# A change to a kernel

A Trainium2 kernel in raw Bass. Each change is traced through the code before it is run; then its result is given, and at the end why.

## The inputs

From the reference program:

~~~python
kernel_name = 'mk_vit_tower_d1_tok_img1024_r4_3bfeac'
~~~

The reference program's inputs, by name, type and shape:

~~~text
x: float32 [16, 4, 128, 256]
L0_tok_w1: float32 [32, 128]
L0_tok_b1: float32 [32]
L0_tok_w2: float32 [512, 32]
L0_tok_b2: float32 [512]
L0_attn_W_qkv: float32 [768, 256]
L0_attn_b_qkv: float32 [768]
L0_attn_W_o: float32 [256, 256]
L0_attn_b_o: float32 [256]
L0_ffn_gate_w: float32 [64, 256]
L0_ffn_gate_bias: float32 [64]
L0_ffn_eg_w: float32 [64, 128, 256]
L0_ffn_eu_w: float32 [64, 128, 256]
L0_ffn_ed_w: float32 [64, 256, 128]
L0_ffn_sg_w: float32 [256, 256]
L0_ffn_su_w: float32 [256, 256]
L0_ffn_sd_w: float32 [256, 256]
~~~

## The kernel

This version passes the check below. Parts that the changes do not touch are left out, as marked.

~~~python
import concourse.bass as bass
from concourse import mybir
from contextlib import ExitStack
F32 = mybir.dt.float32
BF16 = mybir.dt.bfloat16
I32 = mybir.dt.int32
ALU = mybir.AluOpType
ACT = mybir.ActivationFunctionType
AX = mybir.AxisListType.X
SP, PE, POOL = mybir.EngineType.SP, mybir.EngineType.PE, mybir.EngineType.Pool
SCALAR, VECTOR = mybir.EngineType.Activation, mybir.EngineType.DVE
P = 128
NB = 16
NG = 4
D = 256
KT = D // P
TOKENS = NB * P
HID = 32
HEADS, HD = 16, 16
GH = 4
NGRP = HEADS // GH
E, INTER, TOPK = 64, 128, 6
EG, TOPG = 8, 4
EPS = 1e-5
BIG = 3.0e38
# ... lines 26 to 33 stand in the diff
NT = TURNS * U
# ... lines 35 to 46 stand in the diff
def wait(eng, sem, n):
    if not isinstance(n, int) or n > 0:
# ... lines 49 to 56 stand in the diff
        def psum(name):
            return ctx.enter_context(nc.psum_tensor(name, [P, 512], F32))
        def sem(name):
            return ctx.enter_context(nc.semaphore(name))
        const_sb = sb("const_sb", [P, C_COLS])
        def c(name, rows=P):
            at, n = C_AT[name]
            return const_sb[0:rows, at:at + n]
        ident = c("ident")
        ident_b = sb("ident_b", [P, P], BF16)
        causal_b = sb("causal_b", [P, GH, P], BF16)
# ... lines 68 to 74 stand in the diff
        b2_sb = sb("b2_sb", [P, NG])
        wqkv_sb = sb("wqkv_sb", [P, KT, 3 * D])
# ... lines 77 to 92 left out
        h_all = sb("h_all", [P, NB, D])
# ... lines 94 to 104 left out
        prob = sb("prob", [P, 2, GH, P])
        probt = sb("probt", [P, 2, GH, P])
        ot_sb = sb("ot_sb", [P, NGRP, P])
# ... lines 108 to 114 stand in the diff
        gmx = sb("gmx", [P, EG + TOPG])
        gmx8 = sb("gmx8", [P, 8])
# ... lines 117 to 119 left out
        top8 = sb("top8", [P, 8])
        topr = sb("topr", [P, E + 2])
# ... lines 122 to 128 stand in the diff
        wraw = sb("wraw", [P, TOPK])
        wjunk = sb("wjunk", [P, TOPK, E])
        slot_ix = sb("slot_ix", [P, 2, TOPK], I32)
# ... lines 132 to 143 stand in the diff
        slot_i = sb("slot_i", [1, NTAB + U], I32)
# ... lines 145 to 163 stand in the diff
        s = {}
        def S(name):
            if name not in s:
                s[name] = sem(name)
            return s[name]
        weights_in = {name: S(f"{name}_in") for name in ("w1", "b1", "w2", "b2", "wqkv", "bqkv", "wo", "bo", "gbias",
# ... lines 170 to 176 stand in the diff
                     "prob_transposed", "probt_ready", "pv_done", "ot_ready", "ot_turned", "c2_chain", "o_ready",
                     "o_transposed", "ont_ready", "bias_added", "proj_done", "ln_chain", "x2_ready",
# ... lines 179 to 200 stand in the diff
                step(b, b % 2)
            with eng.Fori(2, 6) as i:
                for par in range(2):
# ... lines 204 to 210 left out
        def has(b, lo=0, hi=NB - 1):
            return not isinstance(b, int) or lo <= b <= hi
        def tile_loop(eng, engine, step, first, drain):
            for t in range(first, U):
                step(0, t, t, False)
            last = eng.value_load(last_turn[0:1, 0:1], min_val=0, max_val=TURNS - 1)
            with eng.Fori(1, TURNS) as i:
                with eng.If(i < last + 1):
                    for q in range(U):
                        step(i, q, U * i + q, False)
            for q in range(drain):
                step(last + 1, q, U * last + (U + q), True)
            return last
        def loaded(src, engine, most):
            why = "the table's making bounds it for any counts"
            _, vals = nc.values_load_multi_w_load_instructions(src, engines=[engine], min_val=0, max_val=max(most),
# ... lines 227 to 236 stand in the diff
                sp.dma_start(x_sb[:, j, :, :], x[j].rearrange("g c d -> c g d")).then_inc(x_in[j], 16)
                if j == 0:
# ... lines 239 to 242 left out
            sp.dma_start(const_sb[:], const).then_inc(const_in, 16)
# ... lines 244 to 246 left out
            sp.dma_start(bo_sb[:], bo.to_broadcast([P, D])).then_inc(weights_in["bo"], 16)
            for j in range(1, 4):
                sp.dma_start(x_sb[:, 4 * j:4 * j + 4, :, :].rearrange("p b g d -> p (b g) d"),
                             x[4 * j:4 * j + 4].rearrange("b g c d -> c (b g) d")).then_inc(x_in[3 + j], 16)
            sp.dma_start(gbias_sb[:], gbias.to_broadcast([P, E])).then_inc(weights_in["gbias"], 16)
# ... lines 252 to 297 stand in the diff
                if has(v):
                    pool.wait_ge(S("ln1_done"), v + 1)
                    hb = h_all[:, ds(v, 1), :].rearrange("p a d -> p (a d)")
                    nc.gpsimd.tensor_tensor(hb, hb, bo_sb[:], ALU.add).then_inc(S("bias_added"), 1)
                if has(d):
                    pool.wait_ge(S("row_ready"), d + 1)
                    pool.sem_inc(S("pool_step"), 1)
                    for k in range(TOPK):
# ... lines 306 to 312 stand in the diff
                    for m in range(2):
                        nc.gpsimd.tensor_tensor(
                            kmask[:, par, 8 * m:8 * m + 8, :],
                            kt[:, par, m, :].unsqueeze(1).to_broadcast([P, 8, P]),
# ... lines 317 to 333 stand in the diff
            def sum_image(b):
                act.wait_ge(x_in[min(b, 3 + b // 4)], 16)
                if summed[0]:
                    act.wait_ge(S("sum_act"), summed[0])
                summed[0] += 1
                nc.scalar.activation(junk, x_sb[:, b, :, :].rearrange("p g d -> p (g d)"), ACT.Identity,
                                     accum_out=xsum[:, b:b + 1]).then_inc(S("sum_act"), 1)
            def mixing_tanh(part):
                lo, hi = PARTS[part]
                act.wait_ge(S("tok_hid"), 2 * part + 1)
# ... lines 344 to 354 left out
            def shared_tanh(j):
                for m in range(2):
                    act.wait_ge(S("gu_done"), 4 * j + m + 1)
                    wait(act, S("sh_chain"), 2 * (j - 1) + m + 1)
                    nc.scalar.activation(sth[:, m, :], psG[m][:], ACT.Tanh, scale=0.5).then_inc(S("gu_tanh"), 1)
            def step(b, par):
# ... lines 361 to 440 left out
                    mixing_tanh(1)
# ... lines 442 to 453 stand in the diff
                u = t + 1
                if not tail:
                    act.wait_ge(S("xt_done"), u + 1)
                    wait(act, S("up_done"), u - 1)
                    nc.scalar.copy(xt[:, (q + 1) % 2].rearrange("p a k -> p (a k)"),
                                   psT[(q + 1) % 2][:, 0:D]).then_inc(S("xt_ready"), 1)
                if has(t, 0, NT) and not tail:
                    act.wait_ge(S("up_done"), t + 1)
                    wait(act, S("h_ready"), t - 1)
                    nc.scalar.activation(silu[:, q % 2, :], psS[q % 2][:, 0:INTER], ACT.Silu).then_inc(
                        S("silu_done"), 1)
                if has(t - 1, 0, NT):
                    act.wait_ge(S("h_turned"), t)
# ... lines 467 to 477 stand in the diff
            def link(ins, chain, base, count):
# ... lines 479 to 481 left out
            def start(chain):
# ... lines 483 to 490 stand in the diff
            nc.vector.memset(nt_f[:, 0:1], 1.0)
# ... lines 492 to 495 left out
            def sum_image(b):
                dve.wait_ge(x_in[min(b, 3 + b // 4)], 16)
                nc.vector.reduce_sum(xsum[:, b:b + 1], x_sb[:, b, :, :].rearrange("p g d -> p (g d)"),
                                     axis=AX).then_inc(S("sum_dve"), 1)
            def lk(ins):
                link(ins, "tok_chain", 0, tok)
            def hidden(part):
                lo, hi = PARTS[part]
                n, at = hi - lo, psC if part else psA
# ... lines 505 to 510 left out
                nc.vector.tensor_tensor(g[2], g[0], g[1], ALU.mult).then_inc(S("tok_hid"), 1)
# ... lines 512 to 515 left out
                        nc.vector.tensor_copy(causal_b[:, k, :], c("causal"))
                    nc.vector.tensor_copy(before_b[:], c("before"))
                    nc.vector.tensor_copy(upto_b[:], c("upto", E)).then_inc(S("consts_ready"), 1)
# ... lines 519 to 546 left out
            def image(t, img):
                return t[:, ds(img, 1), :].rearrange("p a d -> p (a d)")
# ... lines 549 to 563 left out
                def done(ins):
                    ins.then_inc(S("ln_chain"), 1)
# ... lines 566 to 587 left out
            def apply(src, dst, which):
                return nc.vector.tensor_scalar(dst, src, mv[:, which, 0:1], rs[:, 1, which:which + 1],
                                               ALU.subtract, ALU.mult)
# ... lines 591 to 613 left out
            def route(d, q, k):
# ... lines 615 to 625 left out
                def done(ins):
                    ins.then_inc(S("g_chain"), 1)
                if k == 1:
                    done(nc.vector.tensor_reduce(gmx[:, 0:EG], score[:].rearrange("p (g e) -> p g e", g=EG),
                                                 axis=AX, op=ALU.max))
# ... lines 631 to 644 left out
                elif k == 8:
                    nc.vector.tensor_scalar(sel_b[:, q, :], topr[:, 0:E], -BIG, None, ALU.is_equal).then_inc(
                        S("sel_ready"), 1)
                    done(nc.vector.reduce_sum(tsum[:], top8[:, 2:8], axis=AX))
                elif k == 9:
                    done(nc.vector.tensor_scalar(tsum[:], tsum[:], 1e-8, None, ALU.add))
# ... lines 651 to 658 stand in the diff
                if k == 0:
# ... lines 660 to 666 stand in the diff
                    nc.vector.tensor_tensor(key[:], key0[:], sel_b[:, q, :], ALU.mult).then_inc(S("d_chain"), 1)
                elif k == 2:
                    dve.wait_ge(S("d_chain"), 2)
                    nc.vector.max(key8[:], key[:]).then_inc(S("d_chain"), 1)
# ... lines 671 to 677 stand in the diff
                            out=wjunk[:, n, :], in0=key[:], scalar=key8[:, n:n + 1], in1=masked[:, q, 0:E],
# ... lines 679 to 686 stand in the diff
                    nc.vector.scalar_tensor_tensor(out=sth[:, m, :], in0=sth[:, m, :], scalar=1.0, in1=psG[m][:],
                                                   op0=ALU.add, op1=ALU.mult).then_inc(S("sh_mul"), 1)
            def shared_mul(j):
                for m in range(2):
# ... lines 691 to 693 left out
                    nc.vector.scalar_tensor_tensor(out=sht[:, j % 2, m, :], in0=sth[:, m, :], scalar=0.5,
                                                   in1=psU[m][:], op0=ALU.mult, op1=ALU.mult).then_inc(
# ... lines 696 to 700 left out
                    nc.vector.tensor_tensor(hb, hb, psD[n % 2][:, 0:D], ALU.add).then_inc(S("h2_ready"), 1)
            def step(b, par):
                a, v, cc, d, e, q = b + 3, b + 1, b - 1, b - 2, b - 3, 1 - par
# ... lines 704 to 777 left out
                at = ln[0]
# ... lines 779 to 781 left out
                at = ln[0]
# ... lines 783 to 791 left out
                if has(a):
                    dve.wait_ge(S("ln_chain"), at + ROOT + 1)
                    wait(dve, S("xn_transposed"), a - 1)
                    apply(image(h_all, a), xn[:, q, :], 0).then_inc(S("ln1_done"), 1)
# ... lines 796 to 802 stand in the diff
                    shared_gate(0)
                    shared_mul(0)
                if isinstance(b, int) and b == NB + 2:
                    shared_out(0)
            dve.wait_ge(weights_in["bqkv"], 16)
            nc.vector.tensor_copy(bv_wide[:], bqkv_sb[:, 4:6].unsqueeze(2).to_broadcast([P, KT, P])).then_inc(
                S("bv_spread"), 1)
            for n in range(2):
# ... lines 811 to 813 left out
                dve.wait_ge(S("mix_chain"), NG)
                nc.vector.bn_stats(st[:, n, :], image(h_all, n)).then_inc(S("ln_chain"), 1)
# ... lines 816 to 820 left out
            for n in range(2):
                dve.wait_ge(S("ln_chain"), 4 + ROOT + 1)
                apply(image(h_all, n), xn[:, n, :], n).then_inc(S("ln1_done"), 1)
            dve.wait_ge(weights_in["bo"], 16)
            dve.wait_ge(S("bv_projected"), 1)
            nc.vector.tensor_tensor(bo_sb[:], bo_sb[:], psC[:, 0:D], ALU.add).then_inc(S("bias_joined"), 1)
            image_loop(dve, step, -1, NB + 2)
            tn = [0]
# ... lines 829 to 841 stand in the diff
            nc.vector.tensor_scalar(past[:], c("tile", E), cum[:, 0:1], None, ALU.is_ge).then_inc(S("t_rows"), 1)
            dve.wait_ge(S("t_past"), 1)
# ... lines 844 to 854 stand in the diff
            lt(nc.vector.tensor_copy(tabf[:, 1:NTAB + 1], rank))
            nc.vector.tensor_single_scalar(tab_i[:, :, 1], rank_i[:], RING - 1, ALU.bitwise_and)
            lt(nc.vector.tensor_single_scalar(slot_i[:, 2:NTAB + 2], rank_i[:], RING - 1, ALU.bitwise_and))
            nc.vector.tensor_tensor(tab_i[:, :, 3], tabf[:, 1:NTAB + 1], tabf[:, 0:NTAB],
                                    ALU.not_equal).then_inc(S("tab_ready"), 1)
            lt(nc.vector.tensor_scalar(live[:], psX[0:1, 0:NTAB:U][:, 0:TURNS + 1], float(E), None, ALU.is_lt))
            lt(nc.vector.reduce_sum(live[:, 0:1], live[:, 0:TURNS], axis=AX))
            nc.vector.tensor_scalar(last_turn[:], live[:, 0:1], -1.0, None, ALU.add).then_inc(S("tab_ready"), 1)
            nc.vector.tensor_copy(turn_slots[:, :, 0:U],
                                  slot_i[:, 0:(TURNS + 1) * U].rearrange("p (t u) -> p t u", u=U))
# ... lines 865 to 874 stand in the diff
                shared_mul(j)
                shared_out(j)
# ... lines 877 to 910 stand in the diff
                return nc.tensor.matmul(*a, **k)
            def both(dst, lhs, rhs):
                for k in range(KT):
                    last = mm(dst, lhs(k), rhs(k), start=k == 0, stop=k == KT - 1)
                return last
            def mixing_in(part):
                lo, hi = PARTS[part]
                n, at = hi - lo, psC if part else psA
# ... lines 919 to 921 left out
                mm(at[0:HID, 0:n], w1_sb[:], xsum[:, lo:hi], start=True, stop=True).then_inc(S("tok_h"), 1)
            def mixing_out(part):
                lo, hi = PARTS[part]
                n, at = hi - lo, psC if part else psA
                pe.wait_ge(weights_in["w2"], 16)
                pe.wait_ge(S("tok_hid"), 2 * part + 2)
                for g in range(NG):
                    last = mm(at[:, g * n:(g + 1) * n], w2_sb[:, g, :], gel[:, 4, lo:hi], start=True, stop=True)
# ... lines 930 to 953 left out
            FIRST_CHUNK = {(NB, 1): 0, (NB, 3): 1, (NB + 1, 1): 2, (NB + 1, 2): 3, (NB + 2, 1): 4}
# ... lines 955 to 960 left out
            def step(b, par):
# ... lines 962 to 975 left out
                def turn(g):
# ... lines 977 to 979 left out
                    for j in range(GH):
                        last = nc.tensor.transpose(psT[sp][:, j * P:(j + 1) * P], prob[:, sp, j, :], ident)
                    last.then_inc(S("prob_transposed"), 1)
                def pv(g):
# ... lines 984 to 988 left out
                    for j in range(GH):
                        last = mm(psO[32 * j:32 * j + 32, g * P:(g + 1) * P], vaug[:, par, GH * g + j, :],
                                  probt[:, sp, j, :], start=True, stop=True)
                    last.then_inc(S("pv_done"), 1)
                def two(dst, src, done):
                    for k in range(KT):
                        last = nc.tensor.transpose(dst[:, k * P:(k + 1) * P], src[:, k * P:(k + 1) * P], ident)
                    last.then_inc(S(done), 1)
                def project(which):
                    for m in which:
                        last = both(psA[:, m * P:(m + 1) * P], lambda k: wqkv_sb[:, k, m * P:(m + 1) * P],
                                    lambda k: xnt[:, par, k, :])
                    last.then_inc(S("qk_done"), 1)
                if has(b):
                    turn(0)
# ... lines 1004 to 1010 stand in the diff
                    for g in range(NGRP):
                        last = nc.tensor.transpose(psX[:, g * P:(g + 1) * P], ot_sb[:, g, :], ident)
                    last.then_inc(S("ot_turned"), 1)
# ... lines 1014 to 1020 left out
                if has(b):
                    turn(1)
                    scores(b, 3, par)
                shared_between(b, 0)
# ... lines 1025 to 1031 stand in the diff
                    two(psA, xn[:, par, :], "xn_transposed")
                if has(cc):
                    pe.wait_ge(S("o_ready"), cc + 1)
# ... lines 1035 to 1069 left out
                    project((0, 1))
                if isinstance(b, int) and b == 0:
# ... lines 1072 to 1091 stand in the diff
                        shared_down(j)
# ... lines 1093 to 1099 stand in the diff
                u = t + 1
                if not tail:
                    uq = (q + 1) % U
                    pe.wait_ge(xt_in[uq], 16 * (i + (q + 1) // U) + 16)
                    wait(pe, S("xt_ready"), u - 1)
                    for k in range(KT):
                        last = nc.tensor.transpose(psT[uq % 2][:, k * P:(k + 1) * P],
                                                   xring[:, uq, k * P:(k + 1) * P], ident)
                    last.then_inc(S("xt_done"), 1)
# ... lines 1109 to 1123 left out
                    nc.tensor.transpose(ps[4 + vq][:, 0:P], hm[:, vq, :], ident).then_inc(S("h_turned"), 1)
# ... lines 1125 to 1134 left out
def kernel(x, L0_tok_w1, L0_tok_b1, L0_tok_w2, L0_tok_b2, L0_attn_W_qkv, L0_attn_b_qkv, L0_attn_W_o, L0_attn_b_o,
# ... lines 1136 to 1144 left out
    def put(name, v):
        at, n = C_AT[name]
        const[:, at:at + n] = v
    p = np.arange(P)
    put("ident", np.eye(P))
# ... lines 1150 to 1164 stand in the diff
    bqkv = np.asarray(L0_attn_b_qkv)
# ... lines 1166 to 1181 left out
~~~

## The check

Each version is built for the chip and then run in the instruction-level simulator with its race detector on. The run must end, and the outputs must be finite and agree with the reference within bounds. A version can fail by a data race, a semaphore race, a deadlock, NaN or inf, wrong values, a read of memory that it has not written, or a refusal by the build. The simulator fills memory that was never written with NaN and refuses most reads of bytes that still belong to an earlier tile.

## Change 1, to the kernel above

~~~diff
--- before.py
+++ after.py
@@ -26,8 +26,8 @@
 NEG = -1.0e30
 REGION = TOKENS + P
 SLOTS = E * REGION
-ROW = D + 2 * TOPK + 1
-W_AT, S_AT, ID_AT = D, D + TOPK, D + 2 * TOPK
+ROW = D + 2
+W_AT, TO_AT = D, D + 1
 NTILES = (TOKENS * TOPK - E) // P + E
 U = 12
 TURNS = -(-NTILES // U)
@@ -35,12 +35,15 @@
 SLOTS_AT = -(-(U + 2) // 4) * 4
 NTAB = NT + 2
 RING = 8
-NACC = 3
+NY = 4
+NFIN = 10
+DEAD = 20
+NOWHERE = 1 << 30
 WCOLS = KT * 2 * INTER + D
 _at = 0
 C_AT = {}
-for _name, _n in (("ident", P), ("causal", P), ("before", P), ("head", 8), ("ebase", E), ("ids", NB),
-                  ("pad", ROW), ("upto", E), ("tile", NTAB), ("part", 1)):
+for _name, _n in (("ident", P), ("causal", P), ("before", P), ("head", 8), ("ebase", E),
+                  ("dest", NB * TOPK), ("spill", 1 + NY), ("upto", E), ("tile", NTAB)):
     C_AT[_name] = (_at, _n)
     _at += _n
 C_COLS = _at
@@ -49,8 +52,8 @@
         eng.wait_ge(sem, n)
 def build(nc, x, w1t, b1, w2t, b2, wqkv, bqkv, wo, bo, gate, gbias, sgu, sd, wexp, const, out):
     ds = bass.ds
-    slots_dram = nc.dram_tensor("slot_rows", (SLOTS + P, ROW), F32, kind="Internal").ap()
-    acc_dram = [nc.dram_tensor(f"acc{a}", (TOKENS + P, D), F32, kind="Internal").ap() for a in range(NACC)]
+    slots_dram = nc.dram_tensor("slot_rows", (SLOTS + DEAD * P, ROW), F32, kind="Internal").ap()
+    y_dram = nc.dram_tensor("y_rows", (TOKENS * TOPK + NY * P, D), F32, kind="Internal").ap()
     with ExitStack() as ctx:
         def sb(name, shape, dt=F32):
             return ctx.enter_context(nc.sbuf_tensor(name, shape, dt))
@@ -68,7 +71,6 @@
         before_b = sb("before_b", [P, P], BF16)
         ones_b = sb("ones_b", [P, P], BF16)
         upto_b = sb("upto_b", [E, E], BF16)
-        ones_f = sb("ones_f", [P, P])
         w1_sb = sb("w1_sb", [P, HID])
         b1_sb = sb("b1_sb", [HID, 1])
         w2_sb = sb("w2_sb", [HID, NG, P])
@@ -108,7 +110,7 @@
         rden = sb("rden", [P, HEADS])
         o_sb = sb("o_sb", [P, D])
         ont = sb("ont", [P, KT, P])
-        row = sb("row", [P, 2, ROW])
+        row = sb("row", [P, 2, TOPK, ROW])
         x2t = sb("x2t", [P, KT, P])
         gth = sb("gth", [P, E])
         score = sb("score", [P, E])
@@ -122,7 +124,7 @@
         tsum = sb("tsum", [P, 1])
         tinv = sb("tinv", [P, 2])
         sel_b = sb("sel_b", [P, 2, E], BF16)
-        selsum = sb("selsum", [P, E], BF16)
+        selsum = sb("selsum", [P, E + 1], BF16)
         key0 = sb("key0", [P, E])
         key = sb("key", [P, E])
         key8 = sb("key8", [P, 8])
@@ -132,12 +134,13 @@
         late = x_sb[:, :, 2:4, :].rearrange("p b g d -> p b (g d)")
         sth, sht = late[:, 0:2, :], late[:, 2:6, :].rearrange("p (t m) n -> p t m n", t=2)
         cnt_i = sb("cnt_i", [E, 2], I32)
-        nt_f = sb("nt_f", [E, 3])
+        n_f = sb("n_f", [E, 1])
+        n_first = sb("n_first", [1, 1])
+        nt_f = sb("nt_f", [E, 4])
         nt_b = sb("nt_b", [E, 1], BF16)
         cum = sb("cum", [E, 1])
         past = sb("past", [E, NTAB])
-        pad_ix = sb("pad_ix", [1, E], I32)
-        tab = sb("tab", [1, 4, NTAB])
+        tab = sb("tab", [1, 5, NTAB])
         tabf = sb("tabf", [1, NTAB + 1])
         tab_i = sb("tab_i", [1, NTAB, 4], I32)
         rank_i = sb("rank_i", [1, NTAB], I32)
@@ -145,19 +148,16 @@
         turn_slots = sb("turn_slots", [1, TURNS + 1, SLOTS_AT], I32)
         live = sb("live", [1, TURNS + 1])
         last_turn = sb("last_turn", [1, 1], I32)
-        myslot = sb("myslot", [P, NTAB])
         wring = sb("wring", [P, RING, WCOLS])
         free = kmask[:].rearrange("p t h k -> p (t h k)")
         xring = free[:, 0:U * ROW].rearrange("p (r n) -> p r n", n=ROW)
-        y = free[:, U * ROW:U * ROW + NACC * D].rearrange("p (a n) -> p a n", n=D)
+        y = sb("y", [P, NY, D])
+        pads = sb("pads", [P, 1 + NY, ROW])
         spare = wring[:].rearrange("p r n -> p (r n)")
-        junk, zeros = spare[:, 0:NG * D], spare[:, NG * D:NG * D + 1024]
+        junk = spare[:, 0:NG * D]
         flat = x_sb[:].rearrange("p b g d -> p (b g d)")
         xt = prob[:, :, 0:KT, :]
         silu, hm, ht = probt[:, :, 0, :], probt[:, :, 1, :], probt[:, :, 2, :]
-        wtile = sb("wtile", [P, U, 1])
-        token_ix = sb("token_ix", [P, U, 1], I32)
-        wtj = sb("wtj", [P, U, TOPK])
         ps = [psum(f"ps{i}") for i in range(8)]
         psS, psT, psO, psA, psX, psC = ps[0:2], ps[2:4], ps[4], ps[5], ps[6], ps[7]
         psG, psU, psD = ps[0:2], ps[2:4], ps[4:6]
@@ -170,7 +170,7 @@
                                                          "gate", "sgu", "sd")}
         const_in = S("const_in")
         x_in = [S(f"x_in{i}") for i in range(7)]
-        for name in ("consts_ready", "zeros_ready", "sum_act", "sum_dve", "tok_chain", "tok_hid", "tok_tanh",
+        for name in ("consts_ready", "sum_act", "sum_dve", "tok_chain", "tok_hid", "tok_tanh",
                      "tok_h", "bv_spread", "bv_projected", "bias_joined", "tok_w", "tok_shift", "tok_exp",
                      "mix_chain", "ln1_done", "xn_transposed", "xnt_ready", "qk_done", "q_ready", "k_ready",
                      "kmask_ready", "v_done", "v_ready", "scores_done", "max_done", "nmax_ready", "exp_done",
@@ -179,22 +179,19 @@
                      "x2_transposed", "x2t_ready", "gate_done", "gate_tanh", "g_chain", "score_read", "sel_ready",
                      "pos_done", "key_read", "d_chain", "pool_step", "gu_done", "gu_tanh", "sh_chain", "sh_mul",
                      "shared_done", "h2_ready", "row_ready", "t_chain", "t_count", "t_cum", "t_past", "t_rows",
-                     "t_rowf", "t_bcast", "tab_ready", "pad_ready", "myslot_ready", "xt_done", "xt_ready",
-                     "up_done", "silu_done", "h_ready", "h_turned", "ht_ready", "down_done", "wt_done", "y_ready",
-                     "fin_chain", "fin_ready"):
+                     "tab_ready", "xt_done", "xt_ready",
+                     "up_done", "silu_done", "h_ready", "h_turned", "ht_ready", "down_done", "pads_zero", "pads_ready", "y_ready",
+                     "fin_sum", "fin_ready"):
             S(name)
         scattered = [S(f"scattered{i}") for i in range(2)]
-        acc_zero = S("acc_zero")
-        padded = [S(f"padded{k}") for k in range(2)]
+        padded = S("padded")
         w_in = [S(f"w_in{q}") for q in range(U)]
         xt_in = [S(f"xt_in{q}") for q in range(U)]
-        added = [S(f"added{a}") for a in range(NACC)]
+        y_out = [S(f"y_out{a}") for a in range(NY)]
         stored = S("stored")
-        FIN = 2
-        CH = FIN * D
-        fin_in = [S(f"fin_in{j}") for j in range(NB // FIN)]
-        NCH = TOKENS * D // P // CH
-        fin_sb = flat[:, 0:NACC * TOKENS * D // P].rearrange("p (i a n) -> p i a n", a=NACC, n=CH)
+        fin_in = [S(f"fin_in{j}") for j in range(NFIN)]
+        fin_sb = flat[:, 0:NFIN * TOPK * D].rearrange("p (i k n) -> p i k n", k=TOPK, n=D)
+        fin_sum = prob[:, :, 0:KT, :].rearrange("p t a k -> p t (a k)")
         block = ctx.enter_context(nc.Block())
         def image_loop(eng, step, first, last):
             for b in range(first, 4):
@@ -227,10 +224,6 @@
                                                                skip_runtime_bounds_check_because=why)
             return [nc.s_assert_within(v, 0, m, skip_runtime_bounds_check_because=why)
                     for v, m in zip(vals, most)]
-        SP_PADS = 36
-        def pad_rows(eng, engine, e):
-            for at in loaded(pad_ix[0:1, e:e + 4], engine, (SLOTS - P,) * 4):
-                eng.dma_start(slots_dram[ds(at, P), :], c("pad")).then_inc(padded[engine == SCALAR], 16)
         @block.sync
         def _(sp):
             for j in range(4):
@@ -252,46 +245,42 @@
             sp.dma_start(gate_sb[:], gate).then_inc(weights_in["gate"], 16)
             sp.dma_start(sgu_sb[:], sgu).then_inc(weights_in["sgu"], 16)
             sp.dma_start(sd_sb[:], sd).then_inc(weights_in["sd"], 16)
-            sp.wait_ge(const_in, 16)
-            sp.wait_ge(S("zeros_ready"), 1)
-            for a in range(NACC):
-                for j in range(4):
-                    sp.dma_start(acc_dram[a][j * 512:(j + 1) * 512, :].rearrange("(p n) d -> p (n d)", p=P),
-                                 zeros).then_inc(acc_zero, 16)
-                sp.dma_start(acc_dram[a][TOKENS:TOKENS + P, :], zeros[:, 0:D]).then_inc(acc_zero, 16)
-            sp.dma_start(slots_dram[SLOTS:SLOTS + P, :], c("pad")).then_inc(acc_zero, 16)
-            sp.wait_ge(S("pad_ready"), 1)
-            for e in range(0, SP_PADS, 4):
-                pad_rows(sp, SP, e)
-            sp.wait_ge(padded[0], 16 * SP_PADS)
-            sp.wait_ge(padded[1], 16 * (E - SP_PADS))
-            sp.wait_ge(acc_zero, 16 * (NACC * 5 + 1))
+            sp.wait_ge(S("pads_ready"), 1)
+            sp.dma_start(slots_dram[0:SLOTS, :].rearrange("(e r) n -> r e n", e=E)[0:P],
+                         pads[:, 0:1, :].to_broadcast([P, E, ROW])).then_inc(padded, 16)
+            for k in range(0, DEAD, NY):
+                sp.dma_start(slots_dram[SLOTS + k * P:SLOTS + (k + NY) * P, :].rearrange("(a r) n -> r a n", a=NY),
+                             pads[:, 1:1 + NY, :]).then_inc(padded, 16)
+            sp.wait_ge(padded, 16 + 16 * (DEAD // NY))
             for par in range(2):
                 sp.wait_ge(scattered[par], 16 * TOPK * NB // 2)
             sp.wait_ge(S("tab_ready"), TABLES)
             def load_tile(i, q, t, tail):
                 u, uq = t + 1, (q + 1) % U
                 at, slot, ex, fresh = loaded(tab_i[0:1, ds(u, 1), :].rearrange("p a b -> p (a b)"), SP,
-                                             (SLOTS, RING - 1, E - 1, 1))
+                                             (SLOTS + (DEAD - 1) * P, RING - 1, E - 1, 1))
                 wait(sp, S("down_done"), u - RING + 1)
                 sp.dma_start(wring[:, ds(slot, 1), :], wexp[ds(ex, 1)].rearrange("a p d -> p a d"),
                              cond=fresh).then_inc(w_in[uq], 16)
-                wait(sp, S("wt_done"), u - U + 1)
+                wait(sp, y_out[uq % NY], 16 * (U // NY * (i + (q + 1) // U - 1) + uq // NY + 1))
                 sp.dma_start(xring[:, uq, :], slots_dram[ds(at, P), :]).then_inc(xt_in[uq], 16)
             last = tile_loop(sp, SP, load_tile, -1, 0)
             sp.wait_ge(xt_in[0], 16 * last + 32)
             sp.wait_ge(w_in[0], 16 * last + 32)
-            for a in range(NACC):
-                sp.wait_ge(added[a], 16 * (U // NACC) * last + 16 * (U // NACC))
-            for j in range(NCH):
-                for a in range(NACC):
-                    sp.dma_start(fin_sb[:, j, a, :].rearrange("p (n d) -> p n d", d=D),
-                                 acc_dram[a][j * FIN * P:(j + 1) * FIN * P, :].rearrange(
-                                     "(n p) d -> p n d", p=P)).then_inc(fin_in[j], 16)
+            for a in range(NY):
+                sp.wait_ge(y_out[a], 16 * (U // NY) * last + 16 * (U // NY))
+            for b in range(NB):
+                wait(sp, S("fin_sum"), b - NFIN + 1)
+                sp.dma_start(fin_sb[:, b % NFIN, :, :].rearrange("p k d -> p (k d)"),
+                             y_dram[b * P * TOPK:(b + 1) * P * TOPK, :].rearrange(
+                                 "(p k) d -> p (k d)", k=TOPK)).then_inc(fin_in[b % NFIN], 16)
         @block.gpsimd
         def _(pool):
-            nc.gpsimd.memset(zeros, 0.0).then_inc(S("zeros_ready"), 1)
             pool.wait_ge(const_in, 16)
+            nc.gpsimd.memset(pads[:], 0.0).then_inc(S("pads_zero"), 1)
+            pool.wait_ge(S("pads_zero"), 1)
+            nc.gpsimd.tensor_copy(pads[:, :, TO_AT:TO_AT + 1].rearrange("p a o -> p (a o)").bitcast(I32),
+                                  c("spill").bitcast(I32)).then_inc(S("pads_ready"), 1)
             pool.wait_ge(S("bias_joined"), 1)
             def step(b, par):
                 v, a, d = b + 1, b + 2, b - 3
@@ -306,7 +295,7 @@
                         nc.gpsimd.indirect_dma_start(
                             out=slots_dram,
                             out_offset=bass.IndirectOffsetOnAxis(ap=slot_ix[:, 1 - par, k:k + 1], axis=0),
-                            in_=row[:, 1 - par, :], in_offset=None).then_inc(scattered[1 - par], 16)
+                            in_=row[:, 1 - par, k, :], in_offset=None).then_inc(scattered[1 - par], 16)
                 if has(a):
                     pool.wait_ge(S("k_ready"), 2 * a + 2)
                     wait(pool, S("scores_done"), NGRP * (a - 1))
@@ -317,17 +306,23 @@
                             c("head").unsqueeze(2).to_broadcast([P, 8, P]), ALU.mult).then_inc(S("kmask_ready"), 1)
             image_loop(pool, step, -2, NB + 2)
             pool.wait_ge(S("tab_ready"), TABLES)
-            def add_tile(i, q, t, tail):
-                a = q % NACC
-                turn = U // NACC * i + q // NACC
+            def scatter_tile(i, q, t, tail):
+                a = q % NY
+                turn = U // NY * i + q // NY
                 pool.wait_ge(S("y_ready"), t + 1)
-                wait(pool, added[a], 16 * turn)
+                wait(pool, y_out[a], 16 * turn)
                 pool.sem_inc(S("pool_step"), 1)
                 nc.gpsimd.indirect_dma_start(
-                    out=acc_dram[a],
-                    out_offset=bass.IndirectOffsetOnAxis(ap=token_ix[:, q, :], axis=0),
-                    in_=y[:, a, :], in_offset=None, compute_op=ALU.add).then_inc(added[a], 16)
-            tile_loop(pool, POOL, add_tile, 0, 0)
+                    out=y_dram,
+                    out_offset=bass.IndirectOffsetOnAxis(ap=xring[:, q, TO_AT:TO_AT + 1].bitcast(I32), axis=0),
+                    in_=y[:, a, :], in_offset=None, bounds_check=TOKENS * TOPK + NY * P - 1,
+                    oob_is_err=False).then_inc(y_out[a], 16)
+            tile_loop(pool, POOL, scatter_tile, 0, 0)
+            for b in range(NB):
+                pool.wait_ge(S("fin_sum"), b + 1)
+                pool.wait_ge(S("h2_ready"), b + 1)
+                nc.gpsimd.tensor_tensor(h_all[:, b, :], h_all[:, b, :], fin_sum[:, b % 2, :], ALU.add).then_inc(
+                    S("fin_ready"), 1)
         @block.scalar
         def _(act):
             summed = [0]
@@ -442,12 +437,8 @@
                 if isinstance(b, int) and b == NB + 1:
                     shared_tanh(0)
             image_loop(act, step, -2, NB + 1)
-            act.wait_ge(S("pad_ready"), 1)
-            for e in range(SP_PADS, E, 4):
-                pad_rows(act, SCALAR, e)
-                if e in (E - 24, E - 16):
-                    shared_tanh(1 if e == E - 24 else 2)
-            shared_tanh(3)
+            for j in range(1, 4):
+                shared_tanh(j)
             act.wait_ge(S("tab_ready"), TABLES)
             nc.scalar.activation(silu[:, 0, :], silu[:, 1, :], ACT.Silu)
             def tile_step(i, q, t, tail):
@@ -467,11 +458,10 @@
                     wait(act, S("down_done"), t - 2)
                     nc.scalar.copy(ht[:, (q + 1) % 2, :], ps[4 + (q + 1) % 2][:, 0:P]).then_inc(S("ht_ready"), 1)
             tile_loop(act, SCALAR, tile_step, -1, 1)
-            for j in range(NCH):
-                act.wait_ge(S("fin_ready"), j + 1)
-                act.dma_start(out[j * FIN * P:(j + 1) * FIN * P, :].rearrange("(n p) d -> p n d", p=P),
-                              fin_sb[:, j, 0, :].rearrange("p (n d) -> p n d", d=D)).then_inc(stored, 16)
-            act.wait_ge(stored, 16 * NCH)
+            for b in range(NB):
+                act.wait_ge(S("fin_ready"), b + 1)
+                act.dma_start(out[b * P:(b + 1) * P, :], h_all[:, b, :]).then_inc(stored, 16)
+            act.wait_ge(stored, 16 * NB)
         @block.vector
         def _(dve):
             tok = [0]
@@ -483,8 +473,8 @@
                 dve.sem_clear(S(chain))
                 return [0]
             nc.vector.memset(ones_b[:], 1.0)
-            nc.vector.memset(ones_f[:], 1.0)
-            nc.vector.memset(selsum[:], 0.0)
+            nc.vector.memset(selsum[:, 0:E], 0.0)
+            nc.vector.memset(selsum[:, E:E + 1], float(DEAD - NY))
             nc.vector.memset(gmx[:, EG:], BIG)
             nc.vector.memset(masked[:, :, E:], BIG)
             nc.vector.memset(vaug[:, :, :, HD + 1:], 0.0)
@@ -651,8 +641,10 @@
                 elif k == 10:
                     done(nc.vector.reciprocal(tinv[:, q:q + 1], tsum[:]))
                 elif k == 11:
-                    done(nc.vector.tensor_copy(row[:, q, ID_AT:ID_AT + 1].bitcast(I32),
-                                               c("ids")[:, ds(d, 1)].bitcast(I32)))
+                    at = C_AT["dest"][0]
+                    done(nc.vector.tensor_copy(
+                        row[:, q, :, TO_AT:TO_AT + 1].rearrange("p k o -> p (k o)").bitcast(I32),
+                        const_sb[:, ds(at + TOPK * d, TOPK)].bitcast(I32)))
                 elif k == ROUTE:
                     pass
             def place(d, q, k):
@@ -660,7 +652,7 @@
                     dve.sem_clear(S("d_chain"))
                     dve.wait_ge(S("pos_done"), d + 1)
                     nc.vector.tensor_tensor(key0[:], psC[:, 0:E], c("ebase"), ALU.add).then_inc(S("key_read"), 1)
-                    nc.vector.tensor_tensor(selsum[:], selsum[:], sel_b[:, q, :], ALU.add).then_inc(
+                    nc.vector.tensor_tensor(selsum[:, 0:E], selsum[:, 0:E], sel_b[:, q, :], ALU.add).then_inc(
                         S("d_chain"), 1)
                 elif k == 1:
                     dve.wait_ge(S("key_read"), d + 1)
@@ -671,7 +663,6 @@
                 elif k == 3:
                     dve.wait_ge(S("d_chain"), 3)
                     nc.vector.tensor_scalar(slot_ix[:, q, :], key8[:, 0:TOPK], 1.0, None, ALU.subtract)
-                    nc.vector.tensor_scalar(row[:, q, S_AT:S_AT + TOPK], key8[:, 0:TOPK], 1.0, None, ALU.subtract)
                 elif k == 4:
                     for n in range(TOPK):
                         nc.vector.scalar_tensor_tensor(
@@ -679,8 +670,8 @@
                             op0=ALU.is_equal, op1=ALU.mult, accum_out=wraw[:, n:n + 1]).then_inc(S("d_chain"), 1)
                 elif k == 5:
                     dve.wait_ge(S("d_chain"), 3 + TOPK)
-                    nc.vector.tensor_scalar(row[:, q, W_AT:W_AT + TOPK], wraw[:], tinv[:, q:q + 1], None,
-                                            ALU.mult).then_inc(S("row_ready"), 1)
+                    nc.vector.tensor_scalar(row[:, q, :, W_AT:W_AT + 1].rearrange("p k o -> p (k o)"), wraw[:],
+                                            tinv[:, q:q + 1], None, ALU.mult).then_inc(S("row_ready"), 1)
             def shared_gate(j):
                 for m in range(2):
                     dve.wait_ge(S("gu_tanh"), 2 * j + m + 1)
@@ -796,7 +787,7 @@
                 if has(cc):
                     dve.wait_ge(S("ln_chain"), at + ROOT + 1)
                     wait(dve, scattered[q], 8 * TOPK * (cc - q))
-                    apply(image(h_all, cc), row[:, q, 0:D], 1).then_inc(S("x2_ready"), 1)
+                    apply(image(h_all, cc).unsqueeze(1).to_broadcast([P, TOPK, D]), row[:, q, :, 0:D], 1).then_inc(S("x2_ready"), 1)
                 if isinstance(b, int) and b == 0:
                     gelu(1)
                 if isinstance(b, int) and b == NB + 1:
@@ -829,13 +820,13 @@
             def lt(ins):
                 link(ins, "t_chain", 0, tn)
             dve.wait_ge(S("t_count"), 1)
+            nc.vector.tensor_copy(n_f[:], psX[0:E, 0:1])
+            nc.vector.tensor_copy(n_first[:], psX[0:1, E:E + 1])
             lt(nc.vector.tensor_scalar(cnt_i[:, 0:1], psX[0:E, 0:1], float(P - 1), None, ALU.add))
             lt(nc.vector.tensor_single_scalar(cnt_i[:, 1:2], cnt_i[:, 0:1], 7, ALU.arith_shift_right))
             lt(nc.vector.tensor_copy(nt_f[:, 1:2], cnt_i[:, 1:2]))
             nc.vector.tensor_scalar(nt_f[:, 2:3], nt_f[:, 1:2], 0.0, None, ALU.is_gt)
-            lt(nc.vector.scalar_tensor_tensor(out=tab[:, 0, 0:E], in0=psX[0:1, E:2 * E], scalar=-1.0,
-                                              in1=c("ebase", 1), op0=ALU.add, op1=ALU.add))
-            nc.vector.tensor_copy(pad_ix[:], tab[:, 0, 0:E]).then_inc(S("pad_ready"), 1)
+            nc.vector.tensor_tensor(nt_f[:, 3:4], psX[0:E, 1:2], n_f[:], ALU.subtract)
             nc.vector.tensor_copy(nt_b[:], nt_f[:, 1:2]).then_inc(S("t_rows"), 1)
             dve.wait_ge(S("t_cum"), 1)
             lt(nc.vector.tensor_copy(cum[:], psX[0:E, 0:1]))
@@ -844,11 +835,11 @@
             ex, before, rank = (psX[0:1, k * NTAB:(k + 1) * NTAB] for k in range(3))
             lt(nc.vector.tensor_tensor(tab[:, 1, :], c("tile", 1), before, ALU.subtract))
             lt(nc.vector.tensor_scalar(tab[:, 1, :], tab[:, 1, :], float(P), None, ALU.mult))
-            lt(nc.vector.scalar_tensor_tensor(out=tab[:, 2, :], in0=ex, scalar=float(REGION), in1=tab[:, 1, :],
+            lt(nc.vector.scalar_tensor_tensor(out=tab[:, 4, :], in0=psC[0:1, 0:NTAB], scalar=n_first[:, 0:1],
+                                              in1=tab[:, 1, :], op0=ALU.add, op1=ALU.subtract))
+            lt(nc.vector.scalar_tensor_tensor(out=tab[:, 2, :], in0=ex, scalar=float(REGION), in1=tab[:, 4, :],
                                               op0=ALU.mult, op1=ALU.add))
-            nc.vector.tensor_scalar(tab[:, 3, :], tab[:, 2, :], float(SLOTS), None, ALU.min).then_inc(
-                S("t_rowf"), 1)
-            dve.wait_ge(S("t_rowf"), 1)
+            lt(nc.vector.tensor_scalar(tab[:, 3, :], tab[:, 2, :], float(SLOTS + (DEAD - 1) * P), None, ALU.min))
             nc.vector.tensor_copy(tab_i[:, :, 0], tab[:, 3, :]).then_inc(S("tab_ready"), 1)
             nc.vector.tensor_scalar(tab_i[:, :, 2], ex, float(E - 1), None, ALU.min).then_inc(S("tab_ready"), 1)
             lt(nc.vector.tensor_copy(rank_i[:], rank))
@@ -865,10 +856,6 @@
             nc.vector.tensor_copy(turn_slots[:, 0:TURNS, U:U + 2],
                                   slot_i[:, U:(TURNS + 1) * U].rearrange("p (t u) -> p t u", u=U)[:, :, 0:2]
                                   ).then_inc(S("tab_ready"), 1)
-            dve.wait_ge(S("t_bcast"), 1)
-            nc.vector.tensor_scalar(myslot[:], psC[:, 0:NTAB], c("part"), None, ALU.add).then_inc(
-                S("myslot_ready"), 1)
-            dve.wait_ge(S("myslot_ready"), 1)
             dve.wait_ge(S("tab_ready"), TABLES)
             for j in range(1, 4):
                 shared_gate(j)
@@ -877,34 +864,24 @@
             def tile_step(i, q, t, tail):
                 if not tail:
                     dve.wait_ge(xt_in[q], 16 * i + 16)
-                    wait(dve, S("y_ready"), t - U + 1)
-                    nc.vector.tensor_copy(token_ix[:, q, :], xring[:, q, ID_AT:ID_AT + 1].bitcast(I32))
-                    nc.vector.scalar_tensor_tensor(
-                        out=wtj[:, q, :], in0=xring[:, q, S_AT:S_AT + TOPK], scalar=myslot[:, ds(t, 1)],
-                        in1=xring[:, q, W_AT:W_AT + TOPK], op0=ALU.is_equal, op1=ALU.mult,
-                        accum_out=wtile[:, q, :]).then_inc(S("wt_done"), 1)
                     dve.wait_ge(S("silu_done"), t + 1)
                     wait(dve, S("h_turned"), t - 1)
                     nc.vector.tensor_tensor(hm[:, q % 2, :], silu[:, q % 2, :], psS[q % 2][:, INTER:2 * INTER],
                                             ALU.mult).then_inc(S("h_ready"), 1)
-                v, a = t - 2, (q - 2) % NACC
+                v, a = t - 2, (q - 2) % NY
                 if has(v, 0, NT):
                     dve.wait_ge(S("down_done"), t - 1)
-                    dve.wait_ge(S("wt_done"), t - 1)
-                    turn = U // NACC * i + (q - 2) // NACC
-                    wait(dve, added[a], 16 * turn)
-                    nc.vector.tensor_scalar(y[:, a, :], ps[6 + q % 2][:, 0:D], wtile[:, (q - 2) % U, :], None,
+                    turn = U // NY * i + (q - 2) // NY
+                    wait(dve, y_out[a], 16 * turn)
+                    nc.vector.tensor_scalar(y[:, a, :], ps[6 + q % 2][:, 0:D],
+                                            xring[:, (q - 2) % U, W_AT:W_AT + 1], None,
                                             ALU.mult).then_inc(S("y_ready"), 1)
             tile_loop(dve, VECTOR, tile_step, 0, 2)
-            for j in range(NCH):
-                dve.wait_ge(fin_in[j], 16 * NACC)
-                f = [fin_sb[:, j, a, :] for a in range(NACC)]
-                rest = h_all[:, FIN * j:FIN * j + FIN, :].rearrange("p b d -> p (b d)")
-                dve.wait_ge(S("h2_ready"), FIN * (j + 1))
-                nc.vector.tensor_tensor(f[0], f[0], f[1], ALU.add).then_inc(S("fin_chain"), 1)
-                nc.vector.tensor_tensor(f[2], f[2], rest, ALU.add).then_inc(S("fin_chain"), 1)
-                dve.wait_ge(S("fin_chain"), 2 * j + 2)
-                nc.vector.tensor_tensor(f[0], f[0], f[2], ALU.add).then_inc(S("fin_ready"), 1)
+            for b in range(NB):
+                dve.wait_ge(fin_in[b % NFIN], 16 * (b // NFIN) + 16)
+                wait(dve, S("fin_ready"), b - 1)
+                nc.vector.tensor_reduce(fin_sum[:, b % 2, :], fin_sb[:, b % NFIN, :, :].rearrange("p k d -> p d k"),
+                                        axis=AX, op=ALU.add).then_inc(S("fin_sum"), 1)
         @block.tensor
         def _(pe):
             def mm(*a, **k):
@@ -1004,7 +981,7 @@
                 if has(e):
                     pe.wait_ge(S("sel_ready"), e + 1)
                     mm(psC[:, 0:E], before_b[:], sel_b[:, q, :], start=True, stop=False)
-                    mm(psC[:, 0:E], ones_b[:], selsum[:], start=False, stop=True).then_inc(S("pos_done"), 1)
+                    mm(psC[:, 0:E], ones_b[:], selsum[:, 0:E], start=False, stop=True).then_inc(S("pos_done"), 1)
                 if has(cc):
                     pe.wait_ge(S("ot_ready"), cc + 1)
                     wait(pe, S("gate_tanh"), cc - 1)
@@ -1025,7 +1002,7 @@
                 if has(d):
                     pe.wait_ge(S("x2_ready"), d + 1)
                     wait(pe, S("o_ready"), cc + 1 if not isinstance(cc, int) else min(cc + 1, NB))
-                    two(psX, row[:, par, :], "x2_transposed")
+                    two(psX, row[:, par, 0, :], "x2_transposed")
                 if has(a):
                     pe.wait_ge(S("ln1_done"), a + 1)
                     wait(pe, S("v_ready"), a)
@@ -1072,20 +1049,19 @@
                     mixing_out(1)
             image_loop(pe, step, -2, NB + 2)
             pe.wait_ge(S("row_ready"), NB)
-            mm(psX[0:E, 0:1], selsum[:], ones_b[:, 0:1], start=True, stop=True)
-            mm(psX[0:1, E:2 * E], ones_b[:, 0:1], selsum[:], start=True, stop=True).then_inc(S("t_count"), 1)
+            mm(psX[0:E, 0:1], selsum[:, 0:E], ones_b[:, 0:1], start=True, stop=True)
+            mm(psX[0:E, 1:2], selsum[:, 1:E + 1], ones_b[:, 0:1], start=True, stop=True)
+            mm(psX[0:1, E:2 * E], ones_b[:, 0:1], selsum[:, 0:E], start=True, stop=True).then_inc(S("t_count"), 1)
             shared_up(1, 0)
             pe.wait_ge(S("t_rows"), 1)
             mm(psX[0:E, 0:1], upto_b[:], nt_b[:], start=True, stop=True).then_inc(S("t_cum"), 1)
             shared_up(1, 1)
             pe.wait_ge(S("t_rows"), 2)
             for k in range(3):
-                last = mm(psX[0:1, k * NTAB:(k + 1) * NTAB], nt_f[:, k:k + 1], past[:], start=True, stop=True)
-            last.then_inc(S("t_past"), 1)
+                mm(psX[0:1, k * NTAB:(k + 1) * NTAB], nt_f[:, k:k + 1], past[:], start=True, stop=True)
+            mm(psC[0:1, 0:NTAB], nt_f[:, 3:4], past[:], start=True, stop=True).then_inc(S("t_past"), 1)
             shared_up(1, 2)
             shared_up(1, 3)
-            pe.wait_ge(S("t_rowf"), 1)
-            mm(psC[:, 0:NTAB], ones_f[0:1, :], tab[:, 3, :], start=True, stop=True).then_inc(S("t_bcast"), 1)
             for j in range(1, 4):
                 for m in range(4):
                     if m == 2:
@@ -1093,7 +1069,6 @@
                     if j < 3:
                         shared_up(j + 1, m)
             pe.wait_ge(S("tab_ready"), TABLES)
-            pe.wait_ge(S("myslot_ready"), 1)
             pe.wait_ge(S("h2_ready"), 16)
             slots = []
             def tile_step(i, q, t, tail):
@@ -1150,15 +1125,14 @@
     put("causal", np.where(p[None, :] > p[:, None], NEG, 0.0))
     put("before", p[:, None] < p[None, :])
     put("head", p[:, None] // HD == np.arange(8)[None, :])
-    put("ebase", np.arange(E)[None, :] * REGION + 1)
-    put("ids", (np.arange(NB)[None, :] * P + p[:, None]).astype(np.int32).view(np.float32))
-    pad = np.zeros((P, ROW), np.float32)
-    pad[:, S_AT:S_AT + TOPK] = -1.0
-    pad[:, ID_AT] = (TOKENS + p).astype(np.int32).view(np.float32)
-    put("pad", pad)
+    put("ebase", np.arange(E)[None, :] * REGION + P + 1)
+    at = (np.arange(NB)[None, :, None] * P + p[:, None, None]) * TOPK + np.arange(TOPK)
+    spill = np.full((P, 1 + NY), NOWHERE, np.int32)
+    spill[:, 1:] = TOKENS * TOPK + np.arange(NY)[None, :] * P + p[:, None]
+    put("spill", spill.view(np.float32))
+    put("dest", at.astype(np.int32).reshape(P, NB * TOPK).view(np.float32))
     put("upto", p[:, None] <= np.arange(E)[None, :])
     put("tile", np.arange(NTAB)[None, :])
-    put("part", p[:, None])
     eg, eu, ed = (np.asarray(w) for w in (L0_ffn_eg_w, L0_ffn_eu_w, L0_ffn_ed_w))
     up = np.stack([eg, eu], 1).reshape(E, 2 * INTER, KT, P).transpose(0, 3, 2, 1).reshape(E, P, KT * 2 * INTER)
     wexp = np.ascontiguousarray(np.concatenate([up, ed.transpose(0, 2, 1)], 2))
~~~

### Trace

1. Hunks in order.
 - Constants: ROW=258, W_AT=256, TO_AT=257; NY, NFIN, DEAD, NOWHERE; `dest` and `spill` replace `ids`, `pad`, `part`.
 - DRAM: `slots_dram` gets 20·128 dead rows; `y_dram` replaces the three accumulators.
 - SBUF: `row` [P,2,6,258], `selsum` [P,65], `n_f`, `n_first`, `nt_f` [E,4], `tab` with 5 rows, own `y`, `pads`; `ones_f`, `myslot`, `wtile`, `token_ix`, `wtj`, `pad_ix` go.
 - Semaphores: `padded` single, `y_out[4]`, `fin_in[10]`, `fin_sum`, `pads_*`; `wt_done`, `added`, `acc_zero`, `myslot_ready`, `t_rowf` and others go.
 - SP: pad writes early, `load_tile` waits on `y_out`, final loads per image.
 - Pool: builds pads, scatters k-specific rows, plain scatter to `y_dram`, final add into `h_all`.
 - ACT: no pads; 16 stores from `h_all`. DVE: route, place, table, tile step, final reduce. PE: count and table matmuls, `row[:, par, 0, :]`.
 - Host: `ebase` moves up by P.

2. Space. Growth: row 12384−2152=10232, pads 5160, y 4096, tab 680 bytes; removals (ones_f, myslot, const columns, wtj, pad_ix) about 2.6 KB. Net is near 17.6 KB. Many allocations are left out, so the total cannot be formed; the large ones (x_sb 65536, wring 24576, kmask 16384, h_all 16384) leave wide room under 208 KiB. `xring` uses 12·258=3096 of kmask's 4096 columns; `fin_sb` uses 15360 of 16384.

3. Region geometry. Real rows start at e·2176+128, since `slot_ix` is key−1. The largest is offset 128+2047=2175, inside the region. Pads fill offsets 0..127. These sets are disjoint, so early pad DMAs do not touch scattered rows.

4. Table. `psX[0:E,1:2]` holds n_{e+1}, with column E giving 16·128=2048. `nt_f[:,3]` is n_{e+1}−n_e, and its masked sum plus `n_first` is n_ex. The tile start is ex·2176+n_ex−128·j. With n=200: j=0 reads offsets 200..327 and j=1 reads 72..199; real rows are 128..327, pads 72..127. Every real row is read once. With n=5, offsets 5..132 hold 123 pads and 5 rows. All integers stay below 2^24.

5. Dead tiles. ex=64 gives SLOTS+2048−128·j, and the minimum clamp never binds for j≥0. Could j pass 16 and leave the dead rows? The loop stops in the turn holding the last live tile, so the furthest prefetch has j≤11. Loads then start at SLOTS+5·128 or above, all written by the five dead-row DMAs (k=0,4,..16), and `padded` is waited for 16+80=96.

6. Spill collisions. Dead tile j scatters to spill block (16−j)%4. Tiles j and j+4 share a block, but also share t%4, hence `y_out[a]`, and Pool waits `wait(pool, y_out[a], 16 * turn)`. Live pads carry 1<<30, above `bounds_check`, with `oob_is_err=False`. The Trainium skill does not say how such a row is dropped; the arguments printed name exactly this case.

7. Table ordering on DVE. `n_f` is copied without a semaphore and read three `lt` instructions later. The body of `link` is left out; its use as issue, increment, wait makes the first `lt` complete after the copy on a strict-FIFO engine. `nt_f[:,3:4]` reads psX before `nt_b...then_inc(S("t_rows"), 1)`, which PE needs before overwriting psX. PE reads column 3 after `t_rows` 2. Each new DVE instruction has one PSUM tensor input at most: psC or psX, with SBUF partner and scalar.

8. psC. PE writes `psC[0:1, 0:NTAB]` (680 bytes) after `row_ready` NB, which follows every `key_read`. `t_past` sits on that last matmul; the skill's TensorE page says matmuls complete in program order, so psX is covered. DVE reads psC before its `tab_ready` increments, and PE waits TABLES before the tile loop reuses ps[7]. The removed `myslot_ready` wait guarded a reader that no longer exists.

9. `row`. The apply writes six copies through a broadcast input [P,6,256] to matching output. Its wait `8 * TOPK * (cc - q)` for cc=2, q=0 is 96, the six scatters of image 0. TO and W columns are written later on DVE, the W write carrying `row_ready`. Views such as "p k o -> p (k o)" merge a step-258 axis with a size-1 axis; the result is one legal step of 258, though the builder's handling of that merge is not visible.

10. xring reuse. First trip t=−1: 16·(−3+1) is negative, no wait. At t=11, u=12, uq=0: wait y_out[0]≥16, tile 0's scatter. At i=1,q=3, uq=4: 32, tile 4, the second on a=0. Last turn follows the same formula. That scatter follows DVE's W read and the matmul chain, so the PE, DVE and Pool reads are all finished. Only one scatter per `y_out` is in flight, so a multiple of 16 is unambiguous.

11. DVE y. At q=0 of turn i, v=12i−2, a=2, turn 3i−1; tile q=10 of turn i−1 has ordinal 3(i−1)+2, equal. Slot (q−2)%12=10 is right, and `xt_in` for it was waited on two steps earlier. The drain trips q=0,1 finish the final two tiles.

12. Final phase. SP waits 48·last+48 on each `y_out`. Each token and k has one destination (b·128+p)·6+k, so every loaded row is written. At b=10 SP waits `fin_sum`≥1 and DVE waits `fin_in[0]`≥32; at b=15, 6 and 32. `fin_sum` slot b%2 waits `fin_ready`≥b−1, so image b−2 is added.

13. Does `fin_sum`, aliasing xt, clash with ACT's last unused xt copy into slot 0? That copy precedes `silu_done` of the last real tile on ACT, a strict FIFO, and that silu feeds the last y and `y_out`. DVE writes only after those. `fin_sb` overlays sth/sht, but PE waited `h2_ready` 16 before any tile, so shared work is over.

14. Hangs. Pool waits `const_in`, whose DMA SP issues before its `pads_ready` wait. ACT's remaining tanh chunks keep order and depend on PE and DVE as before. Final Pool adds need only `fin_sum` and `h2_ready`; stores need `fin_ready`.

15. Precision of integers copied: 1<<30 and values up to 12799 are exact in fp32, so copies on Pool and DVE keep them. The 16 in bf16 is exact.

16. Weighing: no fault remains. The riskiest access is the scatter indexed straight from `xring`, closed by SP's `y_out[uq % NY]` wait. Left uncertain are the size-1 merges and the incomplete space sum. The forecast is a pass.

Verdict before the run: it passes the check (chance of passing: 80 in 100).

### Result

The version passed the check. It also gave the right result on a Trainium2 chip.

## Why change 1 passed

A near version produced NaN or inf:

~~~text
NonfiniteError: slot_rows has 3096 nan elements, 9.375%
~~~

From that version to this one (the hunks that bear on the fault; 11 others are left out):

~~~diff
--- before.py
+++ after.py
@@ -25,5 +25,5 @@
 BIG = 3.0e38
 NEG = -1.0e30
-REGION = TOKENS
+REGION = TOKENS + P
 SLOTS = E * REGION
 ROW = D + 2
@@ -51,6 +53,6 @@
 def build(nc, x, w1t, b1, w2t, b2, wqkv, bqkv, wo, bo, gate, gbias, sgu, sd, wexp, const, out):
     ds = bass.ds
-    slots_dram = nc.dram_tensor("slot_rows", (SLOTS + P, ROW), F32, kind="Internal").ap()
-    y_dram = nc.dram_tensor("y_rows", (P + TOKENS * TOPK, D), F32, kind="Internal").ap()
+    slots_dram = nc.dram_tensor("slot_rows", (SLOTS + DEAD * P, ROW), F32, kind="Internal").ap()
+    y_dram = nc.dram_tensor("y_rows", (TOKENS * TOPK + NY * P, D), F32, kind="Internal").ap()
     with ExitStack() as ctx:
         def sb(name, shape, dt=F32):
@@ -246,4 +246,11 @@
             sp.dma_start(sgu_sb[:], sgu).then_inc(weights_in["sgu"], 16)
             sp.dma_start(sd_sb[:], sd).then_inc(weights_in["sd"], 16)
+            sp.wait_ge(S("pads_ready"), 1)
+            sp.dma_start(slots_dram[0:SLOTS, :].rearrange("(e r) n -> r e n", e=E)[0:P],
+                         pads[:, 0:1, :].to_broadcast([P, E, ROW])).then_inc(padded, 16)
+            for k in range(0, DEAD, NY):
+                sp.dma_start(slots_dram[SLOTS + k * P:SLOTS + (k + NY) * P, :].rearrange("(a r) n -> r a n", a=NY),
+                             pads[:, 1:1 + NY, :]).then_inc(padded, 16)
+            sp.wait_ge(padded, 16 + 16 * (DEAD // NY))
             for par in range(2):
                 sp.wait_ge(scattered[par], 16 * TOPK * NB // 2)
@@ -252,9 +259,9 @@
                 u, uq = t + 1, (q + 1) % U
                 at, slot, ex, fresh = loaded(tab_i[0:1, ds(u, 1), :].rearrange("p a b -> p (a b)"), SP,
-                                             (SLOTS, RING - 1, E - 1, 1))
+                                             (SLOTS + (DEAD - 1) * P, RING - 1, E - 1, 1))
                 wait(sp, S("down_done"), u - RING + 1)
                 sp.dma_start(wring[:, ds(slot, 1), :], wexp[ds(ex, 1)].rearrange("a p d -> p a d"),
                              cond=fresh).then_inc(w_in[uq], 16)
-                wait(sp, S("y_ready"), u - U + 1)
+                wait(sp, y_out[uq % NY], 16 * (U // NY * (i + (q + 1) // U - 1) + uq // NY + 1))
                 sp.dma_start(xring[:, uq, :], slots_dram[ds(at, P), :]).then_inc(xt_in[uq], 16)
             last = tile_loop(sp, SP, load_tile, -1, 0)
@@ -266,9 +273,13 @@
                 wait(sp, S("fin_sum"), b - NFIN + 1)
                 sp.dma_start(fin_sb[:, b % NFIN, :, :].rearrange("p k d -> p (k d)"),
-                             y_dram[P + b * P * TOPK:P + (b + 1) * P * TOPK, :].rearrange(
+                             y_dram[b * P * TOPK:(b + 1) * P * TOPK, :].rearrange(
                                  "(p k) d -> p (k d)", k=TOPK)).then_inc(fin_in[b % NFIN], 16)
         @block.gpsimd
         def _(pool):
             pool.wait_ge(const_in, 16)
+            nc.gpsimd.memset(pads[:], 0.0).then_inc(S("pads_zero"), 1)
+            pool.wait_ge(S("pads_zero"), 1)
+            nc.gpsimd.tensor_copy(pads[:, :, TO_AT:TO_AT + 1].rearrange("p a o -> p (a o)").bitcast(I32),
+                                  c("spill").bitcast(I32)).then_inc(S("pads_ready"), 1)
             pool.wait_ge(S("bias_joined"), 1)
             def step(b, par):
@@ -463,6 +474,6 @@
                 return [0]
             nc.vector.memset(ones_b[:], 1.0)
-            nc.vector.memset(ones_f[:], 1.0)
-            nc.vector.memset(selsum[:], 0.0)
+            nc.vector.memset(selsum[:, 0:E], 0.0)
+            nc.vector.memset(selsum[:, E:E + 1], float(DEAD - NY))
             nc.vector.memset(gmx[:, EG:], BIG)
             nc.vector.memset(masked[:, :, E:], BIG)
@@ -825,10 +836,9 @@
             lt(nc.vector.tensor_tensor(tab[:, 1, :], c("tile", 1), before, ALU.subtract))
             lt(nc.vector.tensor_scalar(tab[:, 1, :], tab[:, 1, :], float(P), None, ALU.mult))
-            nc.vector.scalar_tensor_tensor(out=tab[:, 4, :], in0=psC[0:1, 0:NTAB], scalar=n_first[:, 0:1],
-                                           in1=tab[:, 1, :], op0=ALU.add, op1=ALU.subtract).then_inc(
-                S("t_rowf"), 1)
-            lt(nc.vector.scalar_tensor_tensor(out=tab[:, 2, :], in0=ex, scalar=float(REGION), in1=tab[:, 1, :],
+            lt(nc.vector.scalar_tensor_tensor(out=tab[:, 4, :], in0=psC[0:1, 0:NTAB], scalar=n_first[:, 0:1],
+                                              in1=tab[:, 1, :], op0=ALU.add, op1=ALU.subtract))
+            lt(nc.vector.scalar_tensor_tensor(out=tab[:, 2, :], in0=ex, scalar=float(REGION), in1=tab[:, 4, :],
                                               op0=ALU.mult, op1=ALU.add))
-            lt(nc.vector.tensor_scalar(tab[:, 3, :], tab[:, 2, :], float(SLOTS), None, ALU.min))
+            lt(nc.vector.tensor_scalar(tab[:, 3, :], tab[:, 2, :], float(SLOTS + (DEAD - 1) * P), None, ALU.min))
             nc.vector.tensor_copy(tab_i[:, :, 0], tab[:, 3, :]).then_inc(S("tab_ready"), 1)
             nc.vector.tensor_scalar(tab_i[:, :, 2], ex, float(E - 1), None, ALU.min).then_inc(S("tab_ready"), 1)
@@ -1129,10 +1126,12 @@
     put("before", p[:, None] < p[None, :])
     put("head", p[:, None] // HD == np.arange(8)[None, :])
-    put("ebase", np.arange(E)[None, :] * REGION + 1)
+    put("ebase", np.arange(E)[None, :] * REGION + P + 1)
     at = (np.arange(NB)[None, :, None] * P + p[:, None, None]) * TOPK + np.arange(TOPK)
-    put("dest", (P + at).astype(np.int32).reshape(P, NB * TOPK).view(np.float32))
+    spill = np.full((P, 1 + NY), NOWHERE, np.int32)
+    spill[:, 1:] = TOKENS * TOPK + np.arange(NY)[None, :] * P + p[:, None]
+    put("spill", spill.view(np.float32))
+    put("dest", at.astype(np.int32).reshape(P, NB * TOPK).view(np.float32))
     put("upto", p[:, None] <= np.arange(E)[None, :])
     put("tile", np.arange(NTAB)[None, :])
-    put("part", p[:, None])
     eg, eu, ed = (np.asarray(w) for w in (L0_ffn_eg_w, L0_ffn_eu_w, L0_ffn_ed_w))
     up = np.stack([eg, eu], 1).reshape(E, 2 * INTER, KT, P).transpose(0, 3, 2, 1).reshape(E, P, KT * 2 * INTER)
~~~

The riskiest point is a tile that is not full: `load_tile` always fetches 128 rows from `slots_dram[ds(at, P), :]`, whatever the expert's count. The rule, from the check's text and the message, is that no row may be fetched before something writes it.

In the near version the row address used `tab[:, 1, :]`, which counts forward from the region start, and nothing filled the rows past the count. The message has 3096 NaN elements: 3096 = 12 · 258, and 12 of 128 rows is 9.375%. Likely one tile held 116 real rows and 12 unwritten ones; the message names neither expert nor tile.

Here `in0=ex, scalar=float(REGION), in1=tab[:, 4, :]` counts back from the end of the real rows. A part-full tile therefore reaches down into the 128 rows that `ebase` (`REGION + P + 1`) leaves free. SP fills them in every region from `pads[:, 0:1, :]`, fills the dead rows too, and holds all loads behind `sp.wait_ge(padded, 16 + 16 * (DEAD // NY))`. Dead tiles, clamped to the unwritten `SLOTS` before, now start from column `E` of `selsum`, inside written rows.

The trace in hindsight. The forecast was right. Steps 3 to 5 decided it: real rows at offsets 128 to 2175, pads at 0 to 127, and for n=5 a tile of 123 pads and 5 rows. Dead starts go no lower than SLOTS + 2048 − 11 · 128 = SLOTS + 640, and the wait is 16 + 80 = 96.

Step 16 named the scatter as riskiest, while the near run failed on unwritten slot rows, which those earlier steps close.

Step 7 rested on the left-out body of `link`; steps 2 and 9 left the space total and the size-1 merges open, and step 6 the dropping of out-of-bounds rows. The pass and the right chip result settle these for this version.

To carry over. When padding is moved or removed around fixed 128-row tile loads, work out the rows a part-full tile and an empty tile fetch, and find the completed write for each. A near message's element count divided by the row width shows how many rows lacked one.
